# A change to a kernel

A Trainium2 kernel in raw Bass. Each change is traced through the code before it is run; then its result is given, and at the end why.

## The inputs

From the reference program:

~~~python
kernel_name = 'mk_decoder_postln_d1_seqx_r4_b69df2'
~~~

The reference program's inputs, by name, type and shape:

~~~text
x: float32 [4, 1024, 256]
ctx_1024: float32 [4, 77, 256]
L0_attn_Wq: float32 [256, 256]
L0_attn_bq: float32 [256]
L0_attn_Wk: float32 [256, 64]
L0_attn_bk: float32 [64]
L0_attn_Wv: float32 [256, 64]
L0_attn_bv: float32 [64]
L0_attn_Wo: float32 [256, 256]
L0_attn_bo: float32 [256]
L0_xattn_Wq: float32 [256, 256]
L0_xattn_bq: float32 [256]
L0_xattn_Wk: float32 [256, 256]
L0_xattn_bk: float32 [256]
L0_xattn_Wv: float32 [256, 256]
L0_xattn_bv: float32 [256]
L0_xattn_Wo: float32 [256, 256]
L0_xattn_bo: float32 [256]
L0_ffn_w1: float32 [1024, 256]
L0_ffn_b1: float32 [1024]
L0_ffn_w2: float32 [256, 1024]
L0_ffn_b2: float32 [256]
~~~

## The kernel

This version passes the check below. Parts that the changes do not touch are left out, as marked.

~~~python
from contextlib import ExitStack
import concourse.bass as bass
import numpy as np
from concourse import mybir
ALU = mybir.AluOpType
ACT = mybir.ActivationFunctionType
F32 = mybir.dt.float32
BF16 = mybir.dt.bfloat16
AX_X = mybir.AxisListType.X
ROPMAX = bass.bass_isa.ReduceOp.max
P = 128
B, T, D = 4, 1024, 256
# ... lines 13 to 16 left out
CT = 77
# ... lines 18 to 20 left out
NT = TH // P
# ... lines 22 to 35 left out
def program(nc, io, out):
# ... lines 37 to 52 left out
    with ExitStack() as keep:
        xmax = keep.enter_context(nc.sbuf_tensor("xmax", [P, 2 * B * NT], F32))
        weights = dict(q=keep.enter_context(nc.sbuf_tensor("wq_int", [P, 2, KC * H], BF16)),
                       scale=keep.enter_context(nc.sbuf_tensor("w_scale", [P, 2], F32)))
        ident = keep.enter_context(nc.sbuf_tensor("ident", [P, P], F32))
        project(nc, io, scratch, ident)
        with nc.sbuf_tensor("residual", [P, 2 * B, NT, D], F32) as residual:
            self_attend(nc, keep, io, scratch, ident, residual)
            invert(nc, keep, "inv_s", scratch["u_self"], scratch["inv_self"])
            finish(nc, keep, io, scratch, ident, residual, xmax, weights, cross=False)
            cross_attend(nc, keep, io, scratch, ident, residual)
            invert(nc, keep, "inv_c", scratch["u_cross"], scratch["inv_cross"])
            finish(nc, keep, io, scratch, ident, residual, xmax, weights, cross=True)
        ffn(nc, keep, io, scratch, xmax, weights, out)
class Maker:
# ... lines 68 to 70 left out
    def sb(self, name, shape, dt=F32):
        return self.ctx.enter_context(self.nc.sbuf_tensor(f"{self.prefix}_{name}", shape, dt))
    def ps(self, name, shape):
        return self.ctx.enter_context(self.nc.psum_tensor(f"{self.prefix}_{name}", shape, F32))
    def sem(self, name):
        s = self.keep.enter_context(self.nc.semaphore(f"{self.prefix}_{name}"))
        self.sems.append(s)
        return s
def run_halves(eng, half, peeled=1):
    with eng.Fori(0, B - peeled) as b:
        for u in range(2):
            half(b, u, 2 * peeled)
    for b in range(B - peeled, B):
        for u in range(2):
            half(b, u, 2 * (B - 1 - b) + 1 - u)
def later(b, u, k):
    return b + (u + k) // 2, (u + k) % 2
def done(b, u):
    return b * 2 + (u + 3)
def before(b, u):
    return b * 2 + (u + 1)
def project(nc, io, scratch, ident):
    with ExitStack() as ctx:
# ... lines 94 to 140 left out
        stored = [m.sem(f"stored{u}") for u in range(2)]
        N_STORES = (1 + NT + 1) * 16
        per_half = [q_done, k_done, v_done, q_taken, k_taken, v_taken, cs_done, sc_done, rot_done, p1_done,
# ... lines 144 to 154 left out
        def _(sp):
            for s in per_half:
                sp.sem_inc(s, 2)
            for s in stored:
                sp.sem_inc(s, N_STORES)
            def load(b, u):
                sp.wait_ge(v_done, before(b, u))
                sp.dma_start(xT[:, u], io["xT"].rearrange("(c p) (b u t) -> b u p c t", p=P, b=B, u=2)[
                    bass.ds(b, 1), u].rearrange("a p c t -> (a p) c t")).then_inc(x_in[u], 16)
            def store(b, u):
                sp.wait_ge(p3_done, done(b, u))
                sp.dma_start(scratch["q_parts"][bass.ds(b, 1), :, :, :, :, :, u * TH:(u + 1) * TH].rearrange(
                    "o s a g j h t -> (g j h) (o s a) t"),
                    parts[:, u].rearrange("p s a t -> p (s a) t")).then_inc(stored[u], 16)
                sp.wait_ge(k_p3_done, done(b, u))
                sp.wait_ge(k_copied, done(b, u))
                for s in range(NT):
                    t0 = u * TH + s * P
                    sp.dma_start(scratch["k_rep"][bass.ds(b, 1), :, :, :, :, t0:t0 + P].rearrange(
                        "o k a g j t -> (g j) (o k a) t"),
                        k_blk[32 * s:32 * s + 32, u].rearrange("p k a t -> p (k a) t")).then_inc(stored[u], 16)
                sp.wait_ge(v_taken, done(b, u))
                sp.dma_start(scratch["v_ones"][bass.ds(b, 1), :, :, u * NT:(u + 1) * NT, :].rearrange(
                    "o g p k w -> p (o g) (k w)"),
                    v_st[:, u].rearrange("p g k w -> p g (k w)")).then_inc(stored[u], 16)
# ... lines 180 to 201 left out
            def half(b, u, after):
                if after >= 2:
                    load(*later(b, u, 2))
                store(b, u)
            run_halves(sp, half)
# ... lines 207 to 211 left out
            for s in stored:
                sp.wait_ge(s, N_STORES * (B + 1))
            sp.wait_ge(ctx_stored, 16 * (BLOCKS * KC + 1))
        @block.tensor
        def _(pe):
            pe.wait_ge(q_w_in, 16)
            with pe.Fori(0, B) as b:
                for u in range(2):
                    pe.wait_ge(x_in[u], b * 16 + 16)
                    pe.wait_ge(q_taken, before(b, u))
# ... lines 222 to 227 left out
                    pe.wait_ge(k_taken, before(b, u))
# ... lines 229 to 235 left out
                    pe.wait_ge(v_taken, before(b, u))
# ... lines 237 to 254 left out
        def _(act):
            act.wait_ge(bias_in, 3 * 16)
            with act.Fori(0, B) as b:
                for u in range(2):
                    act.wait_ge(cs_done, before(b, u))
                    act.wait_ge(sc_done, before(b, u))
                    act.wait_ge(k_cs_done, before(b, u))
                    act.wait_ge(k_sc_done, before(b, u))
                    act.wait_ge(q_done, done(b, u))
                    for a in range(2):
                        last = nc.scalar.activation(ab[:, u, a, :], q_ps[:, u, a, :], ACT.Identity,
                                                    bias=q_bias[:, a:a + 1])
                    last.then_inc(q_taken, 1)
                    act.wait_ge(k_done, done(b, u))
                    for a in range(2):
                        last = nc.scalar.activation(kab[:, u, a, :], k_ps[:, u, a * P:(a + 1) * P],
                                                    ACT.Identity, bias=k_bias[:, a:a + 1])
                    last.then_inc(k_taken, 1)
            act.wait_ge(xk_mm, 1)
            for c in range(KC):
                last = nc.scalar.activation(xk[:, c, :], q_ps[:, 0, c, 0:B * CT], ACT.Identity,
                                            bias=xk_bias[:, c:c + 1])
            last.then_inc(xk_taken, 1)
# ... lines 278 to 286 left out
        def _(pool):
# ... lines 288 to 290 left out
            with pool.Fori(0, B) as b:
                for u in range(2):
                    pool.wait_ge(trig_in[u], 32)
                    pool.wait_ge(rot_done, before(b, u))
                    pool.wait_ge(q_taken, done(b, u))
                    nc.gpsimd.tensor_tensor(by_sc[:, u], ab[:, u], q_trig[:, 1:3, u * TH:(u + 1) * TH],
                                            ALU.mult).then_inc(sc_done, 1)
                    pool.wait_ge(k_taken, done(b, u))
                    nc.gpsimd.tensor_tensor(k_by_cs[:, u], kab[:, u], k_trig[:, u, 0:2, :],
                                            ALU.mult).then_inc(k_cs_done, 1)
                    pool.wait_ge(k_cs_done, done(b, u))
                    pool.wait_ge(k_sc_done, done(b, u))
                    nc.gpsimd.tensor_tensor(k_rot[:, u, 0], k_by_cs[:, u, 0], k_by_cs[:, u, 1], ALU.subtract)
                    nc.gpsimd.tensor_tensor(k_rot[:, u, 1], k_by_sc[:, u, 0], k_by_sc[:, u, 1],
                                            ALU.subtract).then_inc(k_rot_done, 1)
                    pool.wait_ge(stored[u], b * N_STORES + N_STORES)
                    pool.wait_ge(k_rot_done, done(b, u))
                    pool.sem_inc(k_seen, 1)
                    nc.gpsimd.tensor_scalar(k_blk[:, u, 0], k_rot[:, u], 1.0, None, ALU.mult).then_inc(k_p1_done, 1)
                    pool.wait_ge(k_p1_done, done(b, u))
                    nc.gpsimd.tensor_tensor(k_rest[:, u], k_rot[:, u], k_blk[:, u, 0],
                                            ALU.subtract).then_inc(k_rest_done, 1)
                    pool.wait_ge(k_rest_done, done(b, u))
                    pool.sem_inc(k_seen, 1)
                    nc.gpsimd.tensor_scalar(k_blk[:, u, 3], k_rest[:, u], 1.0, None, ALU.mult).then_inc(k_p2_done, 1)
                    pool.wait_ge(k_p2_done, done(b, u))
                    nc.gpsimd.tensor_tensor(k_blk[:, u, 5], k_rest[:, u], k_blk[:, u, 3],
                                            ALU.subtract).then_inc(k_p3_done, 1)
        @block.vector
        def _(dve):
            dve.wait_ge(bias_in, 3 * 16)
            dve.wait_ge(ones_done, 3)
            with dve.Fori(0, B) as b:
                for u in range(2):
# ... lines 325 to 327 left out
                    nc.vector.tensor_tensor(by_cs[:, u], ab[:, u], q_trig[:, 0:2, t], ALU.mult).then_inc(cs_done, 1)
                    dve.wait_ge(cs_done, done(b, u))
                    nc.vector.tensor_tensor(rot[:, u, 0], by_cs[:, u, 0], by_cs[:, u, 1], ALU.subtract)
                    dve.wait_ge(k_taken, done(b, u))
                    dve.wait_ge(k_rot_done, before(b, u))
                    nc.vector.tensor_tensor(k_by_sc[:, u], kab[:, u], k_trig[:, u, 1:3, :],
                                            ALU.mult).then_inc(k_sc_done, 1)
                    dve.wait_ge(v_done, done(b, u))
                    dve.wait_ge(stored[u], b * N_STORES + N_STORES)
# ... lines 337 to 342 left out
                    nc.vector.tensor_tensor(rot[:, u, 1], by_sc[:, u, 0], by_sc[:, u, 1],
                                            ALU.subtract).then_inc(rot_done, 1)
# ... lines 345 to 347 left out
                    nc.vector.tensor_tensor(rest[:, u], rot[:, u], parts[:, u, 0], ALU.subtract).then_inc(rest_done, 1)
# ... lines 349 to 351 left out
                    nc.vector.tensor_tensor(parts[:, u, 2], rest[:, u], parts[:, u, 1],
                                            ALU.subtract).then_inc(p3_done, 1)
# ... lines 354 to 359 left out
            nc.vector.tensor_tensor(xk_rest[:, :, :], xk[:, :, :], xk_pt[:, 0], ALU.subtract).then_inc(xk_r, 1)
# ... lines 361 to 367 left out
            nc.vector.tensor_tensor(xk_pt[:, 2], xk_rest[:, :, :], xk_pt[:, 1], ALU.subtract).then_inc(xk_p3, 1)
# ... lines 369 to 376 left out
    for half in range(2):
# ... lines 378 to 387 left out
        for half in range(2):
# ... lines 389 to 403 left out
def add_bias(nc, residual, h, bias, done):
    half = residual[:, bass.ds(h, 1)].rearrange("p o k d -> p (o k) d")
    nc.gpsimd.tensor_tensor(half, half, bias[:, :].rearrange("p (a d) -> p a d", a=1).broadcast_to([P, NT, D]),
                            ALU.add).then_inc(done, 1)
def self_attend(nc, keep, io, scratch, ident, residual):
# ... lines 409 to 428 left out
    with ExitStack() as ctx:
# ... lines 430 to 580 left out
        def _(dve):
# ... lines 582 to 584 left out
            def maximum(b, g, f):
# ... lines 586 to 588 left out
                for k, (h, c, k0, w, diag, col, at) in enumerate(fills[f]):
                    scores_in = mx_ps[:, f % NMAX, at:at + w]
                    if diag:
                        off = sum(widths[:sum(len(x) for x in fills[:f]) + k])
                        last = nc.vector.tensor_tensor_reduce(
                            unused[:, off:off + w], scores_in, mask[:, TH - w:TH], 1.0, -3.0e38,
                            ALU.add, ALU.max, part_max[:, h, col:col + 1])
                    else:
                        last = nc.vector.tensor_reduce(part_max[:, h, col:col + 1], scores_in, AX_X, ALU.max)
                last.then_inc(max_taken, 1)
# ... lines 599 to 606 left out
            def split(b, g):
# ... lines 608 to 611 left out
                nc.vector.tensor_tensor(guard[:, 1, :], turned_max, guard[:, 0, :],
                                        ALU.subtract).then_inc(guard_done, 1)
# ... lines 614 to 634 left out
        def _(act):
            def exps(b, g, u):
                half, kb, q0, w, _ = units[u]
                act.wait_ge(pv_done, b * (NG * NU) + (g * NU + u + 1))
                for x in range(2):
                    act.wait_ge(scores_done, b * (NG * 2 * NU) + (g * 2 * NU + 2 * u + x + 1))
                    nc.scalar.activation(probs[:, u % NBUF, 2 * x:2 * x + 2, 0:w], st_ps[:, x, :, 0:w],
                                         ACT.Exp, scale=QK_SCALE).then_inc(exp_done, 1)
            def take(b, g, half):
                act.wait_ge(pv_done, b * (NG * NU) + (g * NU + (NT if half == 0 else NU) + NBUF))
                act.wait_ge(u_stored[half], b * (NG * 16) + (g * 16 + 16))
                nc.scalar.activation(u_sb[:, half, :], u_ps[:, :], ACT.Copy).then_inc(u_taken, 1)
                act.wait_ge(u_taken, b * (NG * 2) + (g * 2 + half + 2))
                act.dma_start(scratch["u_self"][bass.ds(b, 1), half, g].rearrange("o p t -> (o p) t"),
                              u_sb[:, half, :]).then_inc(u_stored[half], 16)
            for u in range(2):
                exps(0, 0, u)
            def group(b, g, after):
                for u in range(NU):
                    if u < NU - 2:
                        exps(b, g, u + 2)
                    elif after:
                        exps(*ahead(b, g, 1), u + 2 - NU)
                    if u == NT - 1:
                        take(b, g, 0)
                take(b, g, 1)
            run_groups(act, group)
        @block.gpsimd
        def _(pool):
            pool.memset(mask[:, :], 0.0).then_inc(mask_set, 1)
            pool.wait_ge(mask_set, 1)
            pool.affine_select(out=mask[:, TH - P:TH], in_=mask[:, TH - P:TH], compare_op=ALU.is_ge,
                               fill=MASKED, base=0, pattern=[[-1, P]], channel_multiplier=1).then_inc(mask_set, 1)
            def group(b, g, after):
                for u, (half, kb, q0, w, diag) in enumerate(units):
                    if diag:
                        pool.wait_ge(exp_done, b * (NG * 2 * NU) + (g * 2 * NU + 2 * u + 4))
                        pool.sem_inc(exp_seen, 1)
                        block_probs = probs[:, u % NBUF, :, 0:P]
                        pool.affine_select(out=block_probs, in_=block_probs, compare_op=ALU.is_ge, fill=0.0,
                                           base=0, pattern=[[0, HG], [1, P]],
                                           channel_multiplier=-1).then_inc(select_done, 1)
                    if u == NT + 1 and g >= 2:
                        pool.wait_ge(o_bias_in, 16)
                        pool.wait_ge(x_in, b * 32 + ((g - 2) * 16 + 16))
                        add_bias(nc, residual, b * 2 + (g - 2), o_bias, biased)
            run_groups(pool, group)
def invert(nc, keep, name, u, inv):
    with ExitStack() as ctx:
        m = Maker(nc, ctx, keep, name)
        sums = m.sb("sums", [P, TH])
        recip = m.sb("recip", [P, TH])
        sums_in, recip_done, stored = m.sem("sums_in"), m.sem("recip_done"), m.sem("stored")
        block = ctx.enter_context(nc.Block())
        @block.sync
        def _(sp):
            sp.dma_start(sums[:, :], u.rearrange("b f g (h r) t -> (b f g h) r t", r=VW)[:, HD, :]
                         ).then_inc(sums_in, 16)
            sp.wait_ge(recip_done, 1)
            sp.dma_start(inv.rearrange("b f x t -> (b f x) t"), recip[:, :]).then_inc(stored, 16)
            sp.wait_ge(stored, 16)
        @block.vector
        def _(dve):
            dve.wait_ge(sums_in, 16)
            nc.vector.reciprocal(recip[:, :], sums[:, :]).then_inc(recip_done, 1)
def scale_of(nc, largest, scale, done):
    nc.vector.tensor_scalar(scale, largest, MIN_RANGE, 1.0 / QP, ALU.max, ALU.mult).then_inc(done, 1)
def finish(nc, keep, io, scratch, ident, residual, xmax, weights, cross):
    u_dram = scratch["u_cross" if cross else "u_self"]
    inv_dram = scratch["inv_cross" if cross else "inv_self"]
    with ExitStack() as ctx:
        m = Maker(nc, ctx, keep, "fc" if cross else "fs")
        wo = m.sb("wo", [P, KC, D])
        wq = m.sb("wq", [P, KC, KC, P])
        q_bias = m.sb("q_bias", [P, KC])
        minus_half = m.sb("minus_half", [P, NT])
        unnorm = m.sb("unnorm", [P, 2, KC, TH])
        inv = m.sb("inv", [P, 2, KC, TH])
        attn = m.sb("attn", [P, 2, KC, TH])
        y = m.sb("y", [P, 2, NT, D])
# ... lines 715 to 721 stand in the diff
        rest = m.sb("rest", [P, 2, KC, TH])
        parts = m.sb("parts", [P, 2, PARTS, KC, TH], BF16)
        w = m.sb("w", [P, 2, KC * H]) if cross else None
        w_largest = m.sb("w_largest", [P, 2])
        w_over_all = m.sb("w_over_all", [P, 2])
        w_inv = m.sb("w_inv", [P, 2])
        magic = m.sb("magic", [P, 1])
        o_ps = m.ps("o_ps", [P, 2, NT // 2, TH])
        t_ps = m.ps("t_ps", [P, KC, TH])
        q_ps = m.ps("q_ps", [P, KC, TH])
        wo_in = m.sem("wo_in")
        q_weights_in = m.sem("q_weights_in")
        half_in = [m.sem(f"half_in{u}") for u in range(2)]
        const_set = m.sem("const_set")
        stats_seen = m.sem("stats_seen")
        (attn_done, kept, o_done, y_done, stats_done, mv_done, var_done, rstd_done, xn_done, t_done,
         xnT_done) = per_half = [m.sem(n) for n in (
             "attn_done", "kept", "o_done", "y_done", "stats_done", "mv_done", "var_done", "rstd_done",
             "xn_done", "t_done", "xnT_done")]
        if not cross:
# ... lines 742 to 748 stand in the diff
                "w_max", "w_all_max", "w_scaled", "w_inverted", "w_round", "w_done"))
        stored = [m.sem(f"stored{u}") for u in range(2)]
        N_STORES = (2 if cross else 1) * 16
        n_in = 2 * KC * 16
        block = ctx.enter_context(nc.Block())
        @block.sync
        def _(sp):
            for s in per_half:
                sp.sem_inc(s, 2)
            for s in stored:
                sp.sem_inc(s, N_STORES)
            def load(b, u):
                sp.wait_ge(attn_done, before(b, u))
                for c in range(KC):
                    rows = u_dram[bass.ds(b, 1), u, 2 * c:2 * c + 2].rearrange("o g (h r) t -> (o g h) r t", r=VW)
                    sp.dma_start(unnorm[:, u, c, :], rows[:, 0:HD, :]).then_inc(half_in[u], 16)
                    heads = inv_dram[bass.ds(b, 1), u, c * P // HD:(c + 1) * P // HD].rearrange("o x t -> (o x) t")
                    sp.dma_start(inv[:, u, c, :], heads.rearrange("x (d t) -> x d t", d=1).broadcast_to(
                        [P // HD, HD, TH])).then_inc(half_in[u], 16)
            load(0, 0)
            sp.dma_start(wo[:, :, :], io["xwo" if cross else "swo"].rearrange("(c p) n -> p c n", p=P)
                         ).then_inc(wo_in, 16)
            load(0, 1)
            if cross:
                for i, name, chunks in ((0, "w1T", KC), (1, "w2T", HC)):
                    sp.dma_start(w[:, i, :].rearrange("p (c n) -> p c n", c=chunks),
                                 io[name].rearrange("(c p) n -> p c n", p=P)).then_inc(w_in[i], 16)
            else:
                sp.dma_start(wq[:, :, :, :], io["xwq"].rearrange("(c p) (m n) -> p c m n", p=P, m=KC)
                             ).then_inc(q_weights_in, 16)
                sp.dma_start(q_bias[:, :], io["xq_bias"]).then_inc(q_weights_in, 16)
            load(1, 0)
            load(1, 1)
            def half(b, u, after):
                if after >= 4:
                    load(*later(b, u, 4))
            run_halves(sp, half, peeled=2)
            for s in stored:
                sp.wait_ge(s, N_STORES * (B + 1))
        @block.tensor
        def _(pe):
            pe.wait_ge(wo_in, 16)
            def project_out(b, u):
                pe.wait_ge(attn_done, done(b, u))
                pe.wait_ge(y_done, before(b, u))
                for k in range(NT):
                    for c in range(KC):
                        mm = pe.matmul(o_ps[:, u, k // 2, (k % 2) * D:(k % 2 + 1) * D],
                                       attn[:, u, c, k * P:(k + 1) * P], wo[:, c, :],
                                       start=(c == 0), stop=(c == KC - 1))
                mm.then_inc(o_done, 1)
            def transpose(b, u):
                pe.wait_ge(xn_done, done(b, u))
                pe.wait_ge(xnT_done, b * 2 + (u + 2))
                for c in range(KC):
                    for k in range(NT):
                        mm = pe.transpose(t_ps[:, c, k * P:(k + 1) * P], xn[:, u, k, c * P:(c + 1) * P],
                                          ident[:, :])
                mm.then_inc(t_done, 1)
            project_out(0, 0)
            project_out(0, 1)
            transpose(0, 0)
            def half(b, u, after):
                if after >= 2:
                    project_out(*later(b, u, 2))
                if after >= 1:
                    transpose(*later(b, u, 1))
                if not cross:
                    pe.wait_ge(q_weights_in, 32)
                    pe.wait_ge(xnT_done, done(b, u))
                    pe.wait_ge(q_taken, b * 2 + (u + 2))
                    for m_ in range(KC):
                        for c in range(KC):
                            mm = pe.matmul(q_ps[:, m_, :], wq[:, c, m_, :], xnT[:, u, c, :],
                                           start=(c == 0), stop=(c == KC - 1))
                    mm.then_inc(q_done, 1)
            run_halves(pe, half, peeled=2)
        @block.scalar
        def _(act):
            if not cross:
                act.wait_ge(q_weights_in, 32)
            def take_transposed(b, u):
                if cross:
                    act.wait_ge(stored[u], b * N_STORES + N_STORES)
                else:
                    act.wait_ge(q_done, before(b, u))
                act.wait_ge(t_done, done(b, u))
                nc.scalar.activation(xnT[:, u], t_ps[:, :, :], ACT.Copy).then_inc(xnT_done, 1)
                if cross:
                    act.dma_start(scratch["x2"][bass.ds(b, 1), u].rearrange("o p k d -> (o p) k d"),
                                  xn[:, u]).then_inc(stored[u], 16)
                    act.wait_ge(xnT_done, done(b, u))
                    act.dma_start(scratch["x2T"][bass.ds(b, 1), u].rearrange("o p c t -> (o p) c t"),
                                  xnT[:, u]).then_inc(stored[u], 16)
                else:
                    nc.scalar.activation(residual[:, bass.ds(b * 2 + u, 1)], xn[:, u], ACT.Copy).then_inc(kept, 1)
            def take_queries(b, u):
                act.wait_ge(q_done, done(b, u))
                act.wait_ge(p3_done, before(b, u))
                for c in range(KC):
                    last = nc.scalar.activation(q[:, u, c, :], q_ps[:, c, :], ACT.Identity,
                                                bias=q_bias[:, c:c + 1])
                last.then_inc(q_taken, 1)
            def store_queries(b, u):
                act.wait_ge(p3_done, done(b, u))
                act.dma_start(
# ... lines 855 to 861 stand in the diff
                for i in range(2):
                    nc.scalar.activation(w[:, i, :], w[:, i, :], ACT.Identity, bias=magic[:, 0:1],
# ... lines 864 to 869 stand in the diff
                if not cross:
# ... lines 871 to 876 stand in the diff
            pool.memset(magic[:, :], MAGIC).then_inc(const_set, 1)
            pool.memset(minus_half[:, :], -0.5).then_inc(const_set, 1)
            pool.wait_ge(const_set, 2)
            def normalise(b, u):
                pool.wait_ge(half_in[u], b * n_in + n_in)
                pool.wait_ge(o_done, before(b, u))
                nc.gpsimd.tensor_tensor(attn[:, u], unnorm[:, u], inv[:, u], ALU.mult).then_inc(attn_done, 1)
            def invert_std(b, u):
                pool.wait_ge(var_done, done(b, u))
# ... lines 886 to 891 stand in the diff
            invert_std(0, 0)
            if cross:
                pool.wait_ge(w_max, 2)
                pool.partition_all_reduce(w_over_all[:, :], w_largest[:, :], P, ROPMAX).then_inc(w_all_max, 1)
            invert_std(0, 1)
            def half(b, u, after):
                if after >= 3:
                    normalise(*later(b, u, 3))
                if after >= 2:
                    invert_std(*later(b, u, 2))
            run_halves(pool, half, peeled=2)
        @block.vector
        def _(dve):
            def statistics(b, u):
                dve.wait_ge(o_done, done(b, u))
                dve.wait_ge(xn_done, before(b, u))
                nc.vector.tensor_tensor(y[:, u], o_ps[:, u].rearrange("p k (a d) -> p (k a) d", a=2),
                                        residual[:, bass.ds(b * 2 + u, 1)].rearrange("p o k d -> p (o k) d"),
                                        ALU.add).then_inc(y_done, 1)
                dve.wait_ge(y_done, done(b, u))
                for k in range(NT):
                    last = nc.vector.bn_stats(stats[:, u, k, :], y[:, u, k, :])
                last.then_inc(stats_done, 1)
                dve.wait_ge(stats_done, done(b, u))
                dve.sem_inc(stats_seen, 1)
                for k in range(NT):
                    last = nc.vector.bn_aggr(mv[:, u, k, :], stats[:, u, k, :])
# ... lines 919 to 935 stand in the diff
                                        ALU.max, apply_absolute_value=True).then_inc(xmax_done, 1)
            def largest_weight(i):
                dve.wait_ge(w_in[i], 16)
                nc.vector.tensor_reduce(w_largest[:, i:i + 1], w[:, i, :], AX_X, ALU.max,
                                        apply_absolute_value=True).then_inc(w_max, 1)
            for n, (b, u) in enumerate(((0, 0), (0, 1), (1, 0))):
                statistics(b, u)
                if cross and n < 2:
                    largest_weight(n)
                if cross and n == 2:
                    dve.wait_ge(w_all_max, 1)
# ... lines 947 to 953 stand in the diff
            if cross:
                for i in range(2):
                    dve.wait_ge(w_round, i + 1)
                    nc.vector.tensor_scalar(weights["q"][:, i, :], w[:, i, :], MAGIC, None,
                                            ALU.subtract).then_inc(w_done, 1)
            def split(b, u):
                dve.wait_ge(q_taken, done(b, u))
                dve.wait_ge(stored[u], b * N_STORES + N_STORES)
                nc.vector.tensor_copy(parts[:, u, 0], q[:, u]).then_inc(p1_done, 1)
                dve.wait_ge(p1_done, done(b, u))
                nc.vector.tensor_tensor(rest[:, u], q[:, u], parts[:, u, 0], ALU.subtract).then_inc(rest_done, 1)
                dve.wait_ge(rest_done, done(b, u))
                nc.vector.tensor_copy(parts[:, u, 1], rest[:, u]).then_inc(p2_done, 1)
                dve.wait_ge(p2_done, done(b, u))
                nc.vector.tensor_tensor(parts[:, u, 2], rest[:, u], parts[:, u, 1],
                                        ALU.subtract).then_inc(p3_done, 1)
# ... lines 970 to 977 stand in the diff
                    largest(*later(b, u, 3))
            run_halves(dve, half, peeled=2)
def cross_attend(nc, keep, io, scratch, ident, residual):
    NMAX = 2
    NCH = T // P
    with ExitStack() as ctx:
        m = Maker(nc, ctx, keep, "ca")
        q_aug = m.sb("q_aug", [P, NG, HG, T], BF16)
        k_aug = m.sb("k_aug", [P, NG, HG, P], BF16)
        v_aug = m.sb("v_aug", [P, NG, HG, VW])
        probs = m.sb("probs", [P, 2, HG, TH])
        row_max = m.sb("row_max", [P, 2, HG, NCH])
        guard = m.sb("guard", [HG * NCH, 2, 2, P], BF16)
        u_sb = m.sb("u_sb", [P, 2, 2, TH])
        o_bias = m.sb("o_bias", [P, D])
        st_ps = m.ps("st_ps", [P, 2, 2, TH])
        mx_ps = m.ps("mx_ps", [P, NMAX, HG, P])
        u_ps = m.ps("u_ps", [P, 2, TH])
        loaded = [m.sem(f"loaded{g}") for g in range(NG)]
        guard_in = [m.sem(f"guard_in{g}") for g in range(NG)]
        pads_set = m.sem("pads_set")
        o_bias_in = m.sem("o_bias_in")
        biased = m.sem("biased")
        max_mm = m.sem("max_mm")
        max_taken = m.sem("max_taken")
        turned = m.sem("turned")
        guard_high = m.sem("guard_high")
        guard_done = m.sem("guard_done")
        scores_done = m.sem("scores_done")
        exp_done = m.sem("exp_done")
        pv_done = m.sem("pv_done")
        u_taken = [m.sem(f"u_taken{h}") for h in range(2)]
        u_stored = [m.sem(f"u_stored{p}") for p in range(2)]
        N_LOADS = (3 + 1 + 1) * 16
        block = ctx.enter_context(nc.Block())
        @block.sync
        def _(sp):
            sp.sem_inc(exp_done, 2)
            sp.sem_inc(pv_done, 2)
            for s in u_taken:
                sp.sem_inc(s, 1)
            for s in u_stored:
                sp.sem_inc(s, 16)
            def load(b, g):
                q = scratch["xq_parts"][bass.ds(b, 1), :, g // 2, g % 2].rearrange("o s d h t -> (o s) d (h t)")
                r0 = 0
                for n in Q_PARTS_OF_RUN:
                    sp.dma_start(q_aug[r0:r0 + n * HD, g].rearrange("r h t -> r (h t)"),
                                 q[0:n]).then_inc(loaded[g], 16)
                    r0 += n * HD
                sp.wait_ge(pads_set, 2)
                sp.dma_start(k_aug[0:ROWS, g, :, 0:CT],
                             scratch["xk_rep"][g, :, :, bass.ds(b, 1), :].rearrange("r h o t -> r h (o t)")
                             ).then_inc(loaded[g], 16)
                sp.dma_start(v_aug[0:CT, g], scratch["xv_ones"][bass.ds(b, 1), :, g * HG:(g + 1) * HG, :].rearrange(
                    "o t h w -> (o t) h w")).then_inc(loaded[g], 16)
            def load_guard(b, g):
                sp.wait_ge(guard_done, b * NG + (g + 1))
                for s in range(2):
                    sp.dma_start(q_aug[ROWS + s:ROWS + s + 1, g].rearrange("s h (c t) -> s (h c) t", t=P),
                                 guard[:, g % 2, s, :]).then_inc(guard_in[g], 16)
            def store(b, g):
                for s in range(2):
                    sp.wait_ge(u_taken[s], b * NG + (g + 2))
                sp.dma_start(scratch["u_cross"][bass.ds(b, 1), :, g].rearrange("o f p t -> p (o f) t"),
                             u_sb[:, g % 2]).then_inc(u_stored[g % 2], 16)
            for g in range(3):
                load(0, g)
            sp.dma_start(o_bias[:, :], io["xbo"].rearrange("(a n) -> a n", a=1).broadcast_to([P, D])
                         ).then_inc(o_bias_in, 16)
            load_guard(0, 0)
            load_guard(0, 1)
            def group(b, g, after):
                if after >= 3:
                    if not (isinstance(b, int) and b == 0 and g == 0):
                        sp.wait_ge(pv_done, b * (NG * 2) + (g * 2 + 2))
                    load(*ahead(b, g, 3))
                if after >= 2:
                    load_guard(*ahead(b, g, 2))
                store(b, g)
# ... lines 1058 to 1124 left out
        def _(dve):
# ... lines 1126 to 1132 left out
            def split(b, g):
# ... lines 1134 to 1136 left out
                nc.vector.tensor_tensor(guard[:, g % 2, 1, :], mx_ps[0:HG * NCH, 0, 0, :], guard[:, g % 2, 0, :],
                                        ALU.subtract).then_inc(guard_done, 1)
# ... lines 1139 to 1152 left out
        def _(act):
            def exps(b, g, half):
                act.wait_ge(pv_done, b * (NG * 2) + (g * 2 + half + 1))
                for x in range(2):
                    act.wait_ge(scores_done, b * (NG * 4) + (g * 4 + 2 * half + x + 1))
                    nc.scalar.activation(probs[:, half, 2 * x:2 * x + 2, :], st_ps[:, x, :, :],
                                         ACT.Exp, scale=QK_SCALE).then_inc(exp_done, 1)
# ... lines 1160 to 1170 left out
def ffn(nc, keep, io, scratch, xmax, weights, out):
    NCHUNK = 2 * B
    with ExitStack() as ctx:
# ... lines 1174 to 1176 left out
        w_scale = weights["scale"]
# ... lines 1178 to 1183 left out
        scale = m.sb("scale", [P, 2])
# ... lines 1185 to 1197 left out
        mv = m.sb("mv", [P, 2, NT, 2])
        var_eps = m.sb("var_eps", [P, 2, NT])
        neg_mean = m.sb("neg_mean", [P, 2, NT])
        rstd = m.sb("rstd", [P, 2, NT])
        shift = m.sb("shift", [P, 2, NT])
        ps = m.ps("ps", [P, 8, TH])
        norm = xT[:, :, :, :].rearrange("p u c (k d) -> p u (c k) d", d=D)
        (b_in, consts, x_max, x_all_max, x_scaled, x_inverted, s1_done, b1s_done, x_round, x_seen, x_q, mm1,
         gelu_done, hmax_done, h_max, h_all_max, h_scaled, s2_done, h_inverted, b2s_done, h_round, h_q, mm2,
         res_b, y_done, st_done, st_seen, mv_done, var_done, mean_done, rstd_done, shift_done, out_done) = (
             m.sem(n) for n in (
# ... lines 1209 to 1211 left out
                 "st_seen", "mv_done", "var_done", "mean_done", "rstd_done", "shift_done", "out_done"))
# ... lines 1213 to 1220 left out
        def _(sp):
            for s in (x_round, x_q, hmax_done, h_round, h_q, mm2, res_b, y_done, st_done, mv_done, var_done,
                      mean_done, rstd_done, shift_done, out_done):
# ... lines 1224 to 1227 left out
            def load_x(b, u):
                sp.wait_ge(x_q, before(b, u))
                sp.dma_start(xT[:, u], x2T[bass.ds(b * 2 + u, 1)].rearrange("o p c t -> (o p) c t")
                             ).then_inc(x_in[u], 16)
            def load_res(b, u):
                sp.wait_ge(y_done, before(b, u))
# ... lines 1234 to 1248 left out
            def half(b, u, after):
                if after >= 2:
                    load_res(*later(b, u, 2))
                store(b, u)
            run_halves(sp, half)
# ... lines 1254 to 1256 left out
        def _(pe):
# ... lines 1258 to 1267 left out
            with pe.Fori(0, B) as b:
                for u in range(2):
                    pe.wait_ge(y_done, before(b, u))
# ... lines 1271 to 1277 left out
        def _(act):
# ... lines 1279 to 1281 left out
            with act.Fori(0, B) as b:
                for u in range(2):
                    for h in range(HC):
                        act.wait_ge(mm1, b * (2 * HC) + (u * HC + h + 1 + 2 * HC))
                        nc.scalar.activation(h_all[:, bass.ds(b * 2 + u, 1), h, :], ps[:, h, :], ACT.Gelu,
                                             bias=b1s[:, h:h + 1], scale=s1[:, 0:1]).then_inc(gelu_done, 1)
            def round_h(b, u):
                part = h_all[:, bass.ds(b * 2 + u, 1)].rearrange("p o a t -> p (o a t)")
                nc.scalar.activation(part, part, ACT.Identity, bias=magic[:, 0:1],
                                     scale=inv[:, 1:2]).then_inc(h_round, 1)
# ... lines 1292 to 1296 left out
            def half(b, u, after):
                act.wait_ge(shift_done, done(b, u))
                act.wait_ge(out_stored[u], b * 16 + 16)
                for k in range(NT):
                    last = nc.scalar.activation(norm[:, u, k, :], y[:, u, k, :], ACT.Identity,
                                                bias=shift[:, u, k:k + 1], scale=rstd[:, u, k:k + 1])
                last.then_inc(out_done, 1)
                if after >= 3:
                    round_h(*later(b, u, 3))
            run_halves(act, half, peeled=2)
        @block.gpsimd
        def _(pool):
# ... lines 1309 to 1313 left out
            with pool.Fori(0, B) as b:
                for u in range(2):
                    pool.wait_ge(x_in[u], b * 16 + 16)
                    pool.sem_inc(x_seen, 1)
                    nc.gpsimd.tensor_scalar(xT[:, u], xT[:, u], inv[:, 0:1], MAGIC, ALU.mult,
# ... lines 1319 to 1322 left out
                    nc.gpsimd.tensor_scalar(xTq[:, u], xT[:, u], MAGIC, None, ALU.subtract).then_inc(x_q, 1)
# ... lines 1324 to 1327 left out
            nc.gpsimd.tensor_scalar(b2s[:, :], b2[:, :], s2[:, 0:1], None, ALU.mult).then_inc(b2s_done, 1)
# ... lines 1329 to 1336 left out
            def half(b, u, after):
                if after:
                    bias_res(*later(b, u, 1))
                pool.wait_ge(var_done, done(b, u))
                pool.wait_ge(out_done, before(b, u))
                nc.gpsimd.tensor_tensor(rstd[:, u, :], var_eps[:, u, :], minus_half[:, :],
                                        ALU.pow).then_inc(rstd_done, 1)
                pool.wait_ge(rstd_done, done(b, u))
                pool.wait_ge(mean_done, done(b, u))
                nc.gpsimd.tensor_tensor(shift[:, u, :], neg_mean[:, u, :], rstd[:, u, :],
                                        ALU.mult).then_inc(shift_done, 1)
            run_halves(pool, half)
        @block.vector
        def _(dve):
            nc.vector.tensor_reduce(largest[:, 0:1], xmax[:, :], AX_X, ALU.max).then_inc(x_max, 1)
            dve.wait_ge(x_all_max, 1)
            scale_of(nc, over_all[:, 0:1], scale[:, 0:1], x_scaled)
            dve.wait_ge(x_scaled, 1)
            nc.vector.reciprocal(inv[:, 0:1], scale[:, 0:1]).then_inc(x_inverted, 1)
            nc.vector.tensor_tensor(s1[:, :], scale[:, 0:1], w_scale[:, 0:1], ALU.mult).then_inc(s1_done, 1)
            dve.wait_ge(b_in, 32)
            dve.wait_ge(s1_done, 1)
            nc.vector.tensor_scalar(b1s[:, :], b1[:, :], s1[:, 0:1], None, ALU.mult).then_inc(b1s_done, 1)
# ... lines 1360 to 1370 left out
            scale_of(nc, over_all[:, 1:2], scale[:, 1:2], h_scaled)
            dve.wait_ge(h_scaled, 1)
            nc.vector.reciprocal(inv[:, 1:2], scale[:, 1:2]).then_inc(h_inverted, 1)
            nc.vector.tensor_tensor(s2[:, :], scale[:, 1:2], w_scale[:, 1:2], ALU.mult).then_inc(s2_done, 1)
            dve.wait_ge(s2_done, 1)
            def to_integers(b, u):
                dve.wait_ge(h_round, done(b, u))
                dve.wait_ge(mm2, before(b, u))
                nc.vector.tensor_scalar(
                    hq[:, u].rearrange("p a t -> p (a t)"), h_all[:, bass.ds(b * 2 + u, 1)].rearrange(
                        "p o a t -> p (o a t)"), MAGIC, None, ALU.subtract).then_inc(h_q, 1)
            to_integers(0, 0)
            def half(b, u, after):
                if after:
                    to_integers(*later(b, u, 1))
                dve.wait_ge(mm2, done(b, u))
                dve.wait_ge(res_b, done(b, u))
                dve.wait_ge(out_done, before(b, u))
                nc.vector.scalar_tensor_tensor(y[:, u], ps[:, 4 * u:4 * u + NT, 0:D], s2[:, 0:1],
                                               res[:, u], ALU.mult, ALU.add).then_inc(y_done, 1)
                dve.wait_ge(y_done, done(b, u))
                for k in range(NT):
                    last = nc.vector.bn_stats(stats[:, u, k, :], y[:, u, k, :])
                last.then_inc(st_done, 1)
                dve.wait_ge(st_done, done(b, u))
                dve.sem_inc(st_seen, 1)
                for k in range(NT):
                    last = nc.vector.bn_aggr(mv[:, u, k, :], stats[:, u, k, :])
                last.then_inc(mv_done, 1)
                dve.wait_ge(mv_done, done(b, u))
                nc.vector.tensor_scalar(var_eps[:, u, :], mv[:, u, :, 1], EPS, None, ALU.add).then_inc(var_done, 1)
                dve.wait_ge(shift_done, before(b, u))
                nc.vector.tensor_scalar(neg_mean[:, u, :], mv[:, u, :, 0], -1.0, None, ALU.mult).then_inc(mean_done, 1)
            run_halves(dve, half)
# ... lines 1405 to 1451 left out
~~~

## The check

Each version is built for the chip and then run in the instruction-level simulator with its race detector on. The run must end, and the outputs must be finite and agree with the reference within bounds. A version can fail by a data race, a semaphore race, a deadlock, NaN or inf, wrong values, a read of memory that it has not written, or a refusal by the build. The simulator fills memory that was never written with NaN and refuses most reads of bytes that still belong to an earlier tile. The race detector takes semaphore waits and drains, with what follows from them, as order. Queue order serves between TensorE's matmuls and transposes, except in the row-tile case below; on another engine it does not order a compute instruction's write after an earlier compute instruction's read, whatever the distance. It also counts as data races, when nothing orders them, two engines on one PSUM bank and 32-partition quadrant, reads included; two matmuls from different row tiles of one tiling mode into one bank and quadrant; and two Pool instructions in which different Q7 cores both read or both write the same 16 partitions, the cores being counted from each operand's start partition. A wait on an engine's compute instruction covers its earlier compute instructions. Most reads of SBUF or PSUM bytes last written under another tensor's name are refused, padding included.

## Change 1, to the kernel above

~~~diff
--- before.py
+++ after.py
@@ -715,7 +715,9 @@
         stats = m.sb("stats", [P, 2, NT, 6])
         mv = m.sb("mv", [P, 2, NT, 2])
         var_eps = m.sb("var_eps", [P, 2, NT])
+        neg_mean = m.sb("neg_mean", [P, 2, NT])
         rstd = m.sb("rstd", [P, 2, NT])
+        shift = m.sb("shift", [P, 2, NT])
         xn = m.sb("xn", [P, 2, NT, D])
         xnT = m.sb("xnT", [P, 2, KC, TH])
         q = m.sb("q", [P, 2, KC, TH])
@@ -742,7 +744,8 @@
             per_query = (q_done, q_taken, p1_done, rest_done, p2_done, p3_done) = [m.sem(n) for n in (
                 "q_done", "q_taken", "p1_done", "rest_done", "p2_done", "p3_done")]
             per_half += per_query
-        xmax_done = m.sem("xmax_done")
+        xmax_done, mean_done, shift_done = (m.sem(n) for n in ("xmax_done", "mean_done", "shift_done"))
+        per_half += [xmax_done, mean_done, shift_done]
         if cross:
             w_in = [m.sem(f"w_in{i}") for i in range(2)]
             w_max, w_all_max, w_scaled, w_inverted, w_round, w_done = (m.sem(n) for n in (
@@ -855,7 +858,19 @@
                     scratch["xq_parts"][bass.ds(b, 1), :, :, :, :, :, u * TH:(u + 1) * TH].rearrange(
                         "o s c g d h t -> (g d h) (o s c) t"),
                     parts[:, u].rearrange("p s c t -> p (s c) t")).then_inc(stored[u], 16)
+            def layernorm(b, u):
+                act.wait_ge(shift_done, done(b, u))
+                act.wait_ge(t_done, before(b, u))
+                if cross:
+                    act.wait_ge(stored[u], b * N_STORES + N_STORES)
+                    act.wait_ge(xmax_done, before(b, u))
+                for k in range(NT):
+                    last = nc.scalar.activation(xn[:, u, k, :], y[:, u, k, :], ACT.Identity,
+                                                bias=shift[:, u, k:k + 1], scale=rstd[:, u, k:k + 1])
+                last.then_inc(xn_done, 1)
+            layernorm(0, 0)
             take_transposed(0, 0)
+            layernorm(0, 1)
             take_transposed(0, 1)
             if cross:
                 act.wait_ge(w_inverted, 1)
@@ -864,6 +879,7 @@
                                          scale=w_inv[:, i:i + 1]).then_inc(w_round, 1)
             else:
                 take_queries(0, 0)
+            layernorm(1, 0)
             def half(b, u, after):
                 if after >= 2:
                     take_transposed(*later(b, u, 2))
@@ -871,6 +887,8 @@
                     store_queries(b, u)
                     if after >= 1:
                         take_queries(*later(b, u, 1))
+                if after >= 3:
+                    layernorm(*later(b, u, 3))
             run_halves(act, half)
         @block.gpsimd
         def _(pool):
@@ -886,6 +904,10 @@
                 pool.wait_ge(xn_done, before(b, u))
                 nc.gpsimd.tensor_tensor(rstd[:, u, :], var_eps[:, u, :], minus_half[:, :],
                                         ALU.pow).then_inc(rstd_done, 1)
+                pool.wait_ge(rstd_done, done(b, u))
+                pool.wait_ge(mean_done, done(b, u))
+                nc.gpsimd.tensor_tensor(shift[:, u, :], neg_mean[:, u, :], rstd[:, u, :],
+                                        ALU.mult).then_inc(shift_done, 1)
             normalise(0, 0)
             normalise(0, 1)
             normalise(1, 0)
@@ -919,17 +941,7 @@
                 last.then_inc(mv_done, 1)
                 dve.wait_ge(mv_done, done(b, u))
                 nc.vector.tensor_scalar(var_eps[:, u, :], mv[:, u, :, 1], EPS, None, ALU.add).then_inc(var_done, 1)
-            def layernorm(b, u):
-                dve.wait_ge(rstd_done, done(b, u))
-                if cross:
-                    dve.wait_ge(stored[u], b * N_STORES + N_STORES)
-                else:
-                    dve.wait_ge(kept, before(b, u))
-                    dve.wait_ge(t_done, before(b, u))
-                for k in range(NT):
-                    last = nc.vector.tensor_scalar(xn[:, u, k, :], y[:, u, k, :], mv[:, u, k, 0:1],
-                                                   rstd[:, u, k:k + 1], ALU.subtract, ALU.mult)
-                last.then_inc(xn_done, 1)
+                nc.vector.tensor_scalar(neg_mean[:, u, :], mv[:, u, :, 0], -1.0, None, ALU.mult).then_inc(mean_done, 1)
             def largest(b, u):
                 dve.wait_ge(xn_done, done(b, u))
                 nc.vector.tensor_reduce(xmax[:, bass.ds((b * 2 + u) * NT, NT)], xn[:, u], AX_X,
@@ -947,7 +959,6 @@
                     scale_of(nc, w_over_all[:, :], weights["scale"][:, 0:2], w_scaled)
                     dve.wait_ge(w_scaled, 1)
                     nc.vector.reciprocal(w_inv[:, :], weights["scale"][:, 0:2]).then_inc(w_inverted, 1)
-                layernorm(b, u)
                 if cross:
                     largest(b, u)
             statistics(1, 1)
@@ -970,8 +981,6 @@
             def half(b, u, after):
                 if not cross:
                     split(b, u)
-                if after >= 3:
-                    layernorm(*later(b, u, 3))
                 if after >= 4:
                     statistics(*later(b, u, 4))
                 if after >= 3 and cross:
~~~

### Trace

1. Hunks in order.
- SBUF tiles `neg_mean` and `shift`, each `[P, 2, NT]` F32, are added.
- Semaphores `mean_done` and `shift_done` are added. With `xmax_done` they join `per_half`, so SP adds 2 to each.
- ACT gains `layernorm`, writing `xn[:, u]` from `y`, `shift`, `rstd`. It is called for (0,0), (0,1) and (1,0), and inside `half` under `if after >= 3`.
- Pool's `invert_std` gains a self wait on `rstd_done`, a wait on `mean_done`, and the `shift` multiply.
- DVE loses `layernorm`, with its waits on `rstd_done`, `stored`, `kept` and `t_done`. It also loses both call sites and gains the `neg_mean` write.
Below, n = 2b+u; `done` = n+3, `before` = n+1. The range is n = 0..7, as B = 4.

2. Space and build. NT is TH/P with TH = 512 (two halves of T = 1024), so NT = 4. Each new tile is 2·4·4 = 32 bytes per partition, and the full total cannot be formed from the printed lines; growth is tiny. The ACT operands are SBUF fp32, with bias and scale as `[P, 1]` slices, which the Trainium skill's ScalarE page allows as per-partition pointer operands. The Pool multiply has SBUF operands only. Nothing to refuse here.

3. Who writes the new bytes before the first read? `neg_mean[:, 0]` is written by DVE in `statistics(0,0)` after `dve.wait_ge(mv_done, 3)`. Pool waits `mean_done` ≥ 3 (SP's 2 plus DVE's 1) and `rstd_done` ≥ 3, then writes `shift[:, 0]`. ACT waits `shift_done` ≥ 3. That wait also covers `rstd`, an earlier Pool write, and `y`, which DVE wrote before `mean_done`. The reads are fed.

4. Could `mean_done` ≥ 3 be met without SP's 2? DVE would have to finish three statistics. `statistics(1,0)` first waits `xn_done` ≥ 3, and ACT's `layernorm(0,0)` comes only after `shift_done` ≥ 3. Pool must pass `mean_done` ≥ 3 before its first `shift_done` increment. So SP's increment is in already. The same chain serves `shift_done`. For `xmax_done`, n = 0 waits for 1 and n = 1 for 2, both within SP's 2; n = 2 waits for 3, which is `largest(0,0)`.

5. Slot reuse for n against n-2.
- `statistics` waits `xn_done` ≥ n+1, meaning ACT's layernorm n-2 has ended. That orders the rewrites of `y` and `mv`. Layernorm n-2 had waited for `shift_done`, behind which stand Pool's read of `neg_mean` and DVE's own earlier reads of `mv`.
- Pool's rewrites of `rstd` and `shift` stand behind `pool.wait_ge(xn_done, before(b, u))`, printed just above the pow.
- `xn` against the PE reader: `act.wait_ge(t_done, n+1)` covers transpose n-2. In the cross phase, `stored[u]` covers the DMA and `xmax_done` covers DVE's reduce.

6. The removed wait on `kept`: does anything order ACT's own read `residual[...] <- xn[:, u]` before ACT rewrites `xn[:, u]`? Queue order is not enough on ACT. Take n = 2: before `layernorm(1, 0)` ACT has run `take_transposed(0, 1)`, which waits `t_done` ≥ 4. PE's `transpose(0, 1)` waited `xn_done` ≥ 4, which is ACT's `layernorm(0, 1)`, issued after the copy of n = 0. A wait on that instruction covers the earlier copy. With the intended placement later trips have the same shape, so dropping `kept` alone makes no race.

7. Start-up order in the cross phase. Pool runs `invert_std(0,0)`, waits `w_max` ≥ 2, then runs `invert_std(0,1)`. DVE runs statistics 0, weight 0, and largest 0, which needs layernorm 0, needing only the first `invert_std`. It then runs statistics 1 and weight 1, which frees Pool. ACT's `w_inverted` wait needs DVE's statistics 2, which needs layernorm 0 alone. No cycle arises there.

8. Which halves does ACT's layernorm actually cover? The prologue gives n = 0, 1, 2. The rest depend on
`if after >= 3: layernorm(*later(b, u, 3))`
and the caller is the unchanged context line `run_halves(act, half)`. Its default is `peeled=1`. In `run_halves`, the Fori over b = 0..2 calls `half(b, u, 2 * peeled)`, so `after` = 2. The peeled b = 3 gives `2 * (B - 1 - b) + 1 - u`, which is 1 for u = 0 and 0 for u = 1. The values ACT's `half` ever receives are 2, 1 and 0, so `after >= 3` is false at build time everywhere.
The removed DVE call stood under `run_halves(dve, half, peeled=2)`, where `after` is 4 in the loop and 3 at (2,0), so the same test did fire there. ACT thus emits layernorm three times rather than eight.

9. Following the values in the first `finish`, cross=False. `xn_done` starts at 2 and reaches 5 after `layernorm(1, 0)`. No other instruction increments it, the DVE version being gone.
- ACT loop trip (0,0): `take_transposed(1, 0)` waits `t_done` ≥ 5. PE's `transpose(1, 0)` waits `xn_done` ≥ 5, so it passes. Then come `store_queries(0,0)` and `take_queries(0,1)`; no layernorm.
- ACT trip (0,1): `take_transposed(1, 1)` waits `t_done` ≥ 6.
- PE's `transpose(1, 1)` waits `xn_done` ≥ `done(1,1)` = 6. The value stays 5.
- DVE's statistics for n = 5 waits `xn_done` ≥ 6, and Pool's `invert_std` for n = 5 does too. Both stick.
PE, ACT, DVE and Pool stop. SP stops at its closing wait on `stored`, or earlier on `attn_done`. No later instruction can supply the sixth count.

10. Could another fault be met before that? The trips that run, n = 0 to 3, have their buffers ordered by steps 3 to 6. The halves up to n = 2 read written bytes, and ACT stops before taking a transposed n = 3. The stall lies in the self-attention `finish`, so the cross phase and the outputs are never reached.

11. Weighing: the operands, new tiles, semaphore bases and the dropped `kept` wait all hold. The certain fault on every schedule is that `xn_done` ends at 5 while waits ask for 6, because ACT's loop passes `after` no higher than 2. The forecast is a deadlock in the first `finish`.

Verdict before the run: it deadlocks (chance of passing: 2 in 100).

### Result

The version deadlocked.

~~~text
DeadlockException: Deadlock detected!
simulate(): machine quiescent with 6 timeline(s) still parked — deadlock:
  The program has branches, so an instruction said to be still to come may never run.
  Core 0: PE is stuck at I-5863 (RegisterAlu, just before kernel.py:808): fs_xn_done (Sem188) is 5 and must be >= 6. Everything found on this core that adds to it has run; SP I-5705 (EventSemaphore) is the last in program order.
  Core 0: PL is stuck at I-6171 (EventSemaphore, just before kernel.py:905): fs_var_done (Sem186) is 7 and must be >= 8. DVE I-6314 (TensorScalarPtr, kernel.py:943) adds 1 on each pass of its loop, and DVE is stuck in that loop at I-6331; 1 more instruction would add to it.
  Core 0: SP is stuck at I-5800 (EventSemaphore, just after kernel.py:769): fs_stored0 (Sem200) is 32 and must be >= 80. ACT I-6058 (DMACopy, kernel.py:857) adds 16 on each pass of its loop, and ACT is stuck in that loop at I-6073; 1 more instruction would add to it.
  Core 0: ACT is stuck at I-6073 (Activation, kernel.py:839): fs_t_done (Sem189) is 5 and must be >= 6. PE I-5872 (Matmult, kernel.py:808) adds 1 on each pass of its loop, and PE is stuck in that loop at I-5863; 4 more instructions would add to it.
  Core 0: DVE is stuck at I-6331 (RegisterAlu, just before kernel.py:930): fs_o_done (Sem182) is 7 and must be >= 8. PE I-5856 (Matmult, kernel.py:799) adds 1 on each pass of its loop, and PE is stuck in that loop at I-5863; 3 more instructions would add to it.
~~~

## Trying a fix

Step 8 found it: `run_halves(act, half)` never passes `after >= 3`, so `fs_xn_done` (Sem188) stays 5 against PE's 6; the other four stuck engines follow. The repair must emit n = 3..7; `peeled=2` does. The other printed `after >= 3` callers already have it.

~~~diff
--- before.py
+++ after.py
@@ -890,5 +890,5 @@
                 if after >= 3:
                     layernorm(*later(b, u, 3))
-            run_halves(act, half)
+            run_halves(act, half, peeled=2)
         @block.gpsimd
         def _(pool):
~~~

ACT's `after` becomes 4 for b = 0, 1, then 3, 2, 1, 0: five layernorms join the prologue's three, eight in all. Trip n needs `shift_done` for n+3, which rests on statistics n+3 and PE's trip n+1, neither behind that layernorm. The copy of n+1 is covered through `t_done` for n+2. The cross phase, hidden until now, shows no cycle with `xmax_done` or `stored`; a missed race there is the main risk. Chance of passing: 88 in 100.

The patched version passed the check.

The check passes, so every wait now gets its count and no race shows in either `finish`. The patched version was not run on a chip. It cures the fault: the five missing layernorms are emitted, with no wait added and nothing of the change given up. "The other printed `after >= 3` callers already have it" holds for the printed callers of `run_halves`. SP's `group` in `cross_attend` has that test too, but the line that calls it is left out.

## Why change 1 failed

The deciding rule comes from `run_halves`: a call at distance k ahead is emitted for all halves only if the prologue makes the first k and `after` reaches k in the loop. In the loop `after` is `2 * peeled`, so distance 3 needs a `peeled` of at least 2. Before the change, the layernorm stood in DVE's `half`, whose caller had `peeled=2`. ACT's own calls reached only distance 2, for which the default was enough.

A chip would hang too: the wait needs a sixth count that no instruction supplies, and the Trainium skill's page on debugging hangs lists unsatisfiable semaphore waits as a cause (not run).

The trace in hindsight. Steps 8 and 9 decided it.

Step 9 is false where it says DVE's n = 5 statistics wait on `xn_done` "and Pool's `invert_std` for n = 5 does too. Both stick". DVE sticks earlier, at `o_done` 7 against 8, and Pool at `var_done` 7 against 8; neither reaches its `xn_done` wait.

Step 7 is false in "needs layernorm 0 alone". `largest(0, 1)` precedes `statistics(1, 0)` on DVE and waits for layernorm 1. There is still no cycle: ACT issues `layernorm(0, 1)` before the `w_inverted` wait, and weight 1 precedes `largest(0, 1)`.

Step 10 is false in "The trips that run, n = 0 to 3": `o_done` and `var_done` at 7 show that `project_out` and the statistics of n = 4 ran as well. The forecast does not change.

Step 2 takes TH = 512 from a left-out line. The patched version bears out step 6, that dropping the `kept` wait makes no race.

To carry over. When guarded calls move from one engine's loop body to another's, enumerate the `after` values that the new caller's `peeled` yields and count the emitted calls against the largest count that any wait asks for.
